# A change to a kernel

A Trainium2 kernel in raw Bass. Each change is traced through the code before it is run; then its result is given, and at the end why.

## The inputs

From the reference program:

~~~python
kernel_name = 'mk_xattn_ffn_d2_seqx_r4_8a31a8'
~~~

The reference program's inputs, by name, type and shape:

~~~text
x: float32 [16, 256, 256]
ctx_768: float32 [16, 256, 192]
mask_BxS_bk0: bool [16, 256]
L0_xattn_q_w: float32 [256, 256]
L0_xattn_q_b: float32 [256]
L0_xattn_kv_w: float32 [192, 512]
L0_xattn_kv_b: float32 [512]
L0_xattn_proj_w: float32 [256, 256]
L0_xattn_proj_b: float32 [256]
L0_ffn_w_gate: float32 [704, 256]
L0_ffn_w_up: float32 [704, 256]
L0_ffn_w_down: float32 [256, 704]
L1_xattn_Wq: float32 [256, 256]
L1_xattn_Wkv: float32 [512, 192]
L1_ffn_ternary_weight: int32 [256, 256]
L1_ffn_bias: float32 [256]
L1_ffn_act_scale: float32 []
~~~

## The kernel

This version passes the check below. Parts that the changes do not touch are left out, as marked.

~~~python
from contextlib import ExitStack
import concourse.bass as bass
from concourse import mybir
F32 = mybir.dt.float32
F16 = mybir.dt.float16
I32 = mybir.dt.int32
U8 = mybir.dt.uint8
ALU = mybir.AluOpType
ACT = mybir.ActivationFunctionType
AX_X = mybir.AxisListType.X
P = 128
B, N, C = 16, 256, 256
CC = 192
H, D = 16, 16
I = 704
BLK = 16
T = N // P
KC = C // P
CK = CC // 2
IC = 6
IP = IC * P
GC = I // 2
HB = 32
ROWS = 4 * D
MROW = 96
MSC = 64.0
SCALE = float(D) ** -0.5
EPS = 1e-5
WS = 64.0
HS = 16.0
LAG = 3
PASSES = B + LAG
MAGIC = 1.5 * 2.0 ** 23
MISC = """V1 CT PX RO0 RO1 HT0h HT0l PK DN0 PQ PV OT0 OT1 HT1h HT1l OX DN1 XI LF PJ QX Q1 K1 FT
          G00 U00 PMa G01 U01 G10 U10 G11 U11 QMa QMb PMb""".split()
SHARED = 3
MAXIMA = [(0, n) for n in range(8)] + [(1, n) for n in range(16)] + [(0, n) for n in range(8, 16)]
assert len(MISC) % SHARED == 0
def fp4_quantize(nc, step, need, src, blocks, sc, f0, f1, r16, hi, lo, gain):
    n = blocks
# ... lines 41 to 71 left out
def two_layers(nc, x, ctx_768, mask, q_w, q_b, kv_w, kv_b, proj_w, proj_b, w_gate, w_up, w_down,
               wq1, wkv1, wt, bias1, act_scale, out):
    q_dram = [nc.dram_tensor(f"q{l}_parts", [2, H, D, N], F16, kind="Internal").ap() for l in (0, 1)]
    k_dram = [nc.dram_tensor(f"k{l}_parts", [2, H, D, N], F16, kind="Internal").ap() for l in (0, 1)]
    mask = mask.bitcast(U8)
    with ExitStack() as ctx:
        sems = {}
        def sem(name):
            if name not in sems:
                sems[name] = ctx.enter_context(nc.semaphore(name))
            return sems[name]
        def sb(name, shape, dt=F32, stack=ctx):
            return stack.enter_context(nc.sbuf_tensor(name, shape, dt))
        banks = ctx.enter_context(nc.psum_tensor("banks", [P, 8, 512], F32))
# ... lines 86 to 89 left out
        w_q1 = sb("w_q1", [P, 2, KC, C], F16)
        w_pj = sb("w_pj", [P, 2, KC, C], F16)
        w_kv0 = sb("w_kv0", [CK + 1, 2, 2, 2 * C], F16)
        w_kv1 = sb("w_kv1", [CK, 2, 2, 2 * C], F16)
# ... lines 94 to 99 left out
        asc = sb("asc", [P, 1])
        asc_inv = sb("asc_inv", [P, 1])
        minus_half = sb("minus_half", [P, T])
        k_parts = [sb(f"k_parts{l}", [P, 2, 2, N], F16) for l in (0, 1)]
        x_in = sb("x_in", [P, T, C])
        c_in = sb("c_in", [P, T, CC])
        ctxT = sb("ctxT", [CK + 1, 2, 2, N], F16)
# ... lines 107 to 111 left out
        x2 = sb("x2", [P, T, C])
# ... lines 113 to 117 left out
        PER = {"x_loaded": 16, "c_loaded": 16, "m_loaded": 16, "scores_ready": 32, "max_taken": 32,
# ... lines 119 to 134 left out
        PER.update((name, 1) for name in once.split())
        with ExitStack() as own:
# ... lines 137 to 188 left out
            def _(pool):
# ... lines 190 to 200 left out
                made = [0]
                def alone(ins):
                    made[0] += 1
                    ins.then_inc(sem("setup_pool"), 1)
                    pool.wait_ge(sem("setup_pool"), made[0])
# ... lines 206 to 211 left out
                    alone(nc.gpsimd.memset(v_aug[l][:, :, :, D:D + 1], 1.0))
                alone(nc.gpsimd.memset(ctxT[:, :, :, :], 0.0))
                alone(nc.gpsimd.memset(k_parts[1][:, :, :, :], 0.0))
                alone(nc.gpsimd.memset(ctxT[CK:CK + 1, 0, 0, :], 1.0))
                for z in (v1_next, xb, x1, x2, hid):
                    alone(nc.gpsimd.memset(z[:, :, :], 0.0))
                alone(nc.gpsimd.memset(oT[:, :, :], 1.0))
# ... lines 219 to 221 left out
            def _(dve):
                chain = [0]
                def step(ins):
                    chain[0] += 1
                    ins.then_inc(sem("setup_chain"), 1)
                    return chain[0]
                def need(n):
                    dve.wait_ge(sem("setup_chain"), n)
                def link(ins):
                    need(step(ins))
                def split(w, nat):
                    link(nc.vector.tensor_copy(w[:, 0, :, :], nat))
                    nc.vector.tensor_tensor(w[:, 1, :, :], nat, w[:, 0, :, :], ALU.subtract)
# ... lines 235 to 307 left out
        q_parts = [sb(f"q_parts{l}", [P, 2, 2, N], F16) for l in (0, 1)]
# ... lines 309 to 313 left out
        o_n = sb("o_n", [P, T, C])
        o_nT = sb("o_nT", [P, 2, KC, N], F16)
        f_y = sb("f_y", [P, T, C])
        f_q = sb("f_q", [P, 2, T, C], F16)
        f_qT = sb("f_qT", [P, 2, KC, N], F16)
        silu = sb("silu", [P, 2, GC])
        full = {n: sb(f"full_{n}", [P, 2, N]) for n in ("K1", "CT", "PX", "PK", "PQ", "OX", "QX", "Q1")}
        f0 = sb("f0", [P, I])
# ... lines 322 to 324 left out
        q_y = sb("q_y", [P, T, C])
        q_yT = sb("q_yT", [P, 2, KC, N], F16)
# ... lines 327 to 330 left out
        l_xT = sb("l_xT", [P, KC, N], F16)
# ... lines 332 to 338 left out
        def ready(eng, name, i, k=None):
            per = PER[name]
            eng.wait_ge(sem(name), i * per + (per if k is None else k))
            if eng is nc.sync:
                settle(eng)
        def before(eng, name, i):
            eng.wait_ge(sem(name), i * PER[name])
            if eng is nc.sync:
                settle(eng)
        def settle(eng):
            eng.sem_inc(sem("settled"), 1)
        def bank_of(name):
            return 5 + MISC.index(name) % SHARED
        def wait_free(eng, name, i):
            at = MISC.index(name)
            ready(eng, f"misc_read{at % SHARED}", i, at // SHARED)
        def filled(ins, name):
            ins.then_inc(sem(f"misc_filled{MISC.index(name) % SHARED}"), 1)
        def wait_filled(eng, name, i):
            at = MISC.index(name)
            ready(eng, f"misc_filled{at % SHARED}", i, at // SHARED + 1)
        def read(ins, name):
            ins.then_inc(sem(f"misc_read{MISC.index(name) % SHARED}"), 1)
        def wait_read(eng, name, i):
            at = MISC.index(name)
            ready(eng, f"misc_read{at % SHARED}", i, at // SHARED + 1)
        O_BANK = 4
        block = ctx.enter_context(nc.Block())
        @block.sync
        def _(sp):
            def store_parts(which, l):
                parts, dram = (q_parts, q_dram) if which == "q" else (k_parts, k_dram)
                sp.dma_start(dram[l].rearrange("c (m h) d t -> (h d) c m t", m=2),
                             parts[l][:, :, :, :]).then_inc(sem(f"{which}_stored{l}"), 16)
            def fill_stack(which, l):
                dram, dst = (q_dram, 0) if which == "q" else (k_dram, 1)
                for s in range(4):
                    c = s // 2 if which == "q" else s % 2
                    sp.dma_start(stacks[l][dst][s * D:(s + 1) * D, :, :],
                                 dram[l][c].rearrange("h d t -> d h t")).then_inc(sem(f"{which}_stack{l}"), 16)
            def load_max(l, f):
                heads = slice("ab".index(f) * H // 2, ("ab".index(f) + 1) * H // 2)
                for c in range(2):
                    sp.dma_start(stacks[l][0][MROW + c:MROW + c + 1, heads, :],
                                 m_T[l]["ab".index(f)][c * H // 2:(c + 1) * H // 2, :]
                                 ).then_inc(sem(f"m_stack{l}{f}"), 16)
            with sp.Fori(1, PASSES + 1) as i:
# ... lines 386 to 399 left out
                ready(sp, "q_part_lo0", i)
                before(sp, "q_stack0", i)
                store_parts("q", 0)
                ready(sp, "k_stored0", i)
                ready(sp, "pv_done", i, 4)
                fill_stack("k", 0)
                ready(sp, "q_stored0", i)
                fill_stack("q", 0)
                wait_read(sp, "LF", i)
                sp.dma_start(out[((i + B - 4) & (B - 1)), :, :].rearrange("(t p) c -> p t c", p=P),
                             res[:, :, :]).then_inc(sem("out_stored"), 16)
                ready(sp, "q_part_lo1", i)
                before(sp, "q_stack1", i)
                store_parts("q", 1)
                ready(sp, "q_stored1", i)
                fill_stack("q", 1)
                wait_read(sp, "PMa", i)
                load_max(0, "a")
                ready(sp, "xb_ready", i)
                sp.dma_start(x_in[:, :, :], x[(i & (B - 1)), :, :].rearrange("(t p) c -> p t c", p=P)
                             ).then_inc(sem("x_loaded"), 16)
                sp.dma_start(c_in[:, :, :], ctx_768[(i & (B - 1)), :, :].rearrange("(t p) c -> p t c", p=P)
                             ).then_inc(sem("c_loaded"), 16)
                for l, f in ((1, "a"), (1, "b"), (0, "b")):
                    wait_read(sp, "PQ"[l] + "M" + f, i)
                    load_max(l, f)
            sp.wait_ge(sem("x_loaded"), 16 * (PASSES + 2))
            sp.wait_ge(sem("c_loaded"), 16 * (PASSES + 2))
            for f in "ab":
# ... lines 429 to 434 left out
        def _(pe):
            def transpose32(name, src, rows, i):
                wait_free(pe, name, i)
                for c in range(2):
                    for t in range(T):
                        last = nc.tensor.transpose(
                            banks[0:rows, bank_of(name), c * N + t * P:c * N + (t + 1) * P],
                            src[:, t, c * rows:(c + 1) * rows], ident[:, :])
                filled(last, name)
            def transpose16(name, srcs, rows, i):
                wait_free(pe, name, i)
                t16 = bank(bank_of(name)).bitcast(F16)
                for n, s in enumerate(srcs):
                    last = nc.tensor.transpose(t16[0:rows, n * P:(n + 1) * P], s, ident16[:, :])
                filled(last, name)
            def product(dst, a, b, chunks):
# ... lines 451 to 453 left out
                return last
            def features(name, w, xT, rows, i):
                wait_free(pe, name, i)
                for m in range(2):
                    last = product(bank(bank_of(name))[:, m * N:(m + 1) * N],
                                   lambda p, c: w[0:rows[c], p, c, m * P:(m + 1) * P],
                                   lambda p, c: xT[0:rows[c], p, c, :], range(2))
                filled(last, name)
            def tokens(name, xT, w, rows, at, i):
                wait_free(pe, name, i)
                for t in range(T):
                    last = product(bank(bank_of(name))[:, t * C:(t + 1) * C],
                                   lambda p, c: xT[0:rows[c], p, c, t * P:(t + 1) * P],
                                   lambda p, c: w[0:rows[c], p, c, at:at + C], range(len(rows)))
                filled(last, name)
            def scores(l, n, i):
                t, pair = n % T, n // T
                at = MAXIMA.index((l, n))
                ready(pe, "max_taken", i, at - 1)
                for k in range(2):
                    h = 2 * pair + k
                    last = nc.tensor.matmul(bank(at % 2)[:, k * N:(k + 1) * N],
                                            stacks[l][0][0:MROW, h, t * P:(t + 1) * P],
                                            stacks[l][1][0:MROW, h, :], start=True, stop=True)
                last.then_inc(sem("scores_ready"), 1)
# ... lines 479 to 485 left out
            def values(l, g, c, i):
# ... lines 487 to 495 left out
                if c == T - 1:
                    last.then_inc(sem("pv_done"), 1)
            def attend(l, g, i, maxima_of=()):
                for j in range(4):
                    if g < 4:
                        scores_t(l, 4 * g + j, i)
                    if j < len(maxima_of):
                        scores(*maxima_of[j], i)
                    if g > 0 and j in (1, 2):
                        values(l, g - 1, j - 1, i)
            def o_rows(name, t, i):
                wait_free(pe, name, i)
                for g in range(4):
                    last = nc.tensor.transpose(bank(bank_of(name))[:, g * P:(g + 1) * P],
                                               oT[:, g, t * P:(t + 1) * P], ident[:, :])
                filled(last, name)
            def hidden_t(t, i):
                for p in range(2):
                    transpose16(f"HT{t}" + "hl"[p], [hq[:, t, p, c * P:(c + 1) * P] for c in range(IC)], P, i)
            def gate_up(t, c, i):
                for name, off in ((f"G{t}{c}", 0), (f"U{t}{c}", I)):
                    wait_free(pe, name, i)
                    last = product(bank(bank_of(name))[:, 0:GC],
                                   lambda p, k: f_qT[:, p, k, t * P:(t + 1) * P],
                                   lambda p, k: w_gu[:, p, k, off + c * GC:off + (c + 1) * GC], range(KC))
                    filled(last, name)
            def max_t(l, f, i):
                ready(pe, f"m_parts_ready{l}{f}", i)
                transpose16("PQ"[l] + "M" + f,
                            [m_parts[l]["ab".index(f)][:, t, :, :].rearrange("p c h -> p (c h)")
                             for t in range(T)], H, i)
            def down(t, i):
                name = f"DN{t}"
                wait_free(pe, name, i)
                filled(product(bank(bank_of(name))[:, 0:C],
                               lambda p, c: hqT[:, p, c, t * P:(t + 1) * P],
                               lambda p, c: w_dn[:, p, c, :], range(IC)), name)
            with pe.Fori(1, PASSES + 1) as i:
                tokens("V1", ctxT, w_kv1, (CK, CK), C, i)
                before(pe, "m_stack0a", i)
                before(pe, "m_stack0b", i)
                attend(0, 0, i)
                ready(pe, "c_loaded", i)
                transpose32("CT", c_in, CK, i)
                ready(pe, "P_y", i)
                transpose32("PX", p_y, P, i)
                before(pe, "o_bank_read", i)
                o_rows("RO0", 0, i)
                o_rows("RO1", 1, i)
                attend(0, 1, i)
                ready(pe, "hq_ready", i, 1)
                hidden_t(0, i)
                attend(0, 2, i)
                ready(pe, "ctxT_lo", i)
                features("PK", w_kv0, ctxT, (CK + 1, CK), i)
                attend(0, 3, i)
                wait_read(pe, "HT0l", i)
                down(0, i)
                ready(pe, "p_yT_lo", i)
                features("PQ", w_q0, p_yT, (P, P), i)
                attend(0, 4, i)
                tokens("PV", ctxT, w_kv0, (CK + 1, CK), C, i)
                ready(pe, "o_bank_read", i, 2)
                o_rows("OT0", 0, i)
                o_rows("OT1", 1, i)
                ready(pe, "hq_ready", i, 2)
                hidden_t(1, i)
                wait_read(pe, "OT1", i)
                transpose32("OX", o_n, P, i)
                wait_read(pe, "HT1l", i)
                down(1, i)
                ready(pe, "l_x_ready", i)
                transpose16("XI", [l_x[:, t, c * P:(c + 1) * P] for c in range(KC) for t in range(T)], P, i)
                wait_read(pe, "XI", i)
                wait_free(pe, "LF", i)
                for t in range(T):
                    for c in range(KC):
                        last = nc.tensor.matmul(bank(bank_of("LF"))[:, t * C:(t + 1) * C],
                                                l_xT[:, c, t * P:(t + 1) * P],
                                                w_t[:, c, :], start=(c == 0), stop=(c == KC - 1))
                filled(last, "LF")
                ready(pe, "o_nT_lo", i)
                tokens("PJ", o_nT, w_pj, (P, P), 0, i)
                ready(pe, "k_stack0", i)
                ready(pe, "q_stack0", i)
                for n in range(4):
                    scores(0, n, i)
                ready(pe, "Q_y", i)
                transpose32("QX", q_y, P, i)
                for n in range(4, 6):
                    scores(0, n, i)
                ready(pe, "q_yT_lo", i)
                features("Q1", w_q1, q_yT, (P, P), i)
                features("K1", w_kv1, ctxT, (CK, CK), i)
                ready(pe, "f_q_ready", i)
                transpose16("FT", [f_q[:, p, t, c * P:(c + 1) * P] for p in range(2) for c in range(KC)
                                   for t in range(T)], P, i)
                for n in range(6, 8):
                    scores(0, n, i)
                wait_read(pe, "FT", i)
                ready(pe, "k_stack1", i)
                for k in range(4):
                    gate_up(k // 2, k % 2, i)
                    if k == 0:
                        max_t(0, "a", i)
                        ready(pe, "q_stack1", i)
                    for n in range(2 * k, 2 * k + 2):
                        scores(1, n, i)
                for n in range(8, 12):
                    scores(1, n, i)
                    if n == 9:
                        max_t(1, "a", i)
                ready(pe, "m_stack1a", i)
                ready(pe, "v_aug1_ready", i)
                attend(1, 0, i, [(1, n) for n in range(12, 16)])
                attend(1, 1, i, [(0, n) for n in range(8, 12)])
                max_t(1, "b", i)
                for n in range(12, 14):
                    scores(0, n, i)
                ready(pe, "m_stack1b", i)
                attend(1, 2, i, [(0, n) for n in range(14, 16)])
                attend(1, 3, i)
                max_t(0, "b", i)
                attend(1, 4, i)
        @block.scalar
        def _(act):
            def exp(l, g, i):
                for h in range(4 * g, 4 * g + 4):
                    at = l * H + h
                    ready(act, "sT_filled", i, at + 1)
                    if h % 4 == 0:
                        ready(act, "pv_done", i, l * 4 + g - 1)
                    nc.scalar.activation(probs[:, h % 8, :], bank(2 + h % 2), ACT.Exp, scale=SCALE
                                         ).then_inc(sem("probs_ready"), 1)
            def copy_o(l, half, i):
                wait_filled(act, "OT1" if l else "RO1", i)
                ready(act, "pv_done", i, 4 * l + 2 * half + 2)
                nc.scalar.activation(oT[:, 2 * half:2 * half + 2, :],
                                     bank(O_BANK).rearrange("p (g n) -> p g n", g=2), ACT.Copy
                                     ).then_inc(sem("o_bank_read"), 1)
            def halves(name, rows=P):
                return banks[0:rows, bank_of(name), :].rearrange("p (c n) -> p c n", c=2)
            def hi_and_full(name, hi, rows, i):
                wait_filled(act, name, i)
                nc.scalar.activation(hi, halves(name, rows), ACT.Copy)
                read(nc.scalar.activation(full[name][0:rows, :, :], halves(name, rows), ACT.Copy), name)
            def copy16(name, dst, src, i):
                wait_filled(act, name, i)
                read(nc.scalar.activation(dst, src(bank(bank_of(name)).bitcast(F16)), ACT.Copy), name)
            def copy_max(l, f, i):
                before(act, f"m_stack{l}{f}", i)
                copy16("PQ"[l] + "M" + f, m_T[l]["ab".index(f)][:, :], lambda b: b[0:H, 0:N], i)
            def hidden_T(t, i):
                for p in range(2):
                    copy16(f"HT{t}" + "hl"[p], hqT[:, p, :, t * P:(t + 1) * P],
                           lambda b: b[:, 0:IP].rearrange("p (c n) -> p c n", c=IC), i)
            def silu_of(t, c, i):
                ready(act, "hid_ready", i, 2 * t + c - 1)
                wait_filled(act, f"G{t}{c}", i)
                read(nc.scalar.activation(silu[:, c, :], bank(bank_of(f"G{t}{c}"))[:, 0:GC], ACT.Silu,
                                          scale=1.0 / WS), f"G{t}{c}")
            with act.Fori(1, PASSES + 1) as i:
                wait_filled(act, "V1", i)
                ready(act, "v_aug1_ready", i)
                read(nc.scalar.activation(v1_next[:, :, :], halves("V1"), ACT.Copy), "V1")
                exp(0, 0, i)
                hi_and_full("CT", ctxT[0:CK, 0, :, :], CK, i)
                hi_and_full("PX", p_yT[:, 0, :, :], P, i)
                exp(0, 1, i)
                hidden_T(0, i)
                exp(0, 2, i)
                copy_o(0, 0, i)
                before(act, "k_stored0", i)
                hi_and_full("PK", k_parts[0][:, 0, :, :], P, i)
                exp(0, 3, i)
                before(act, "q_stored0", i)
                wait_filled(act, "PQ", i)
                for dst in (q_parts[0][:, 0, :, :], full["PQ"]):
                    for m in range(2):
                        ins = nc.scalar.activation(dst[:, m, :], bank(bank_of("PQ"))[:, m * N:(m + 1) * N],
                                                   ACT.Identity, bias=qb[:, m:m + 1])
                read(ins, "PQ")
                copy_o(0, 1, i)
                wait_filled(act, "PV", i)
                read(nc.scalar.activation(v_aug[0][:, :, :, 0:D],
                                          bank(bank_of("PV")).rearrange("p (t h d) -> p t h d", t=T, h=H),
                                          ACT.Copy), "PV")
                hidden_T(1, i)
                hi_and_full("OX", o_nT[:, 0, :, :], P, i)
                copy16("XI", l_xT[:, :, :].rearrange("p c n -> p (c n)"), lambda b: b[:, 0:KC * N], i)
                hi_and_full("QX", q_yT[:, 0, :, :], P, i)
                before(act, "q_stored1", i)
                hi_and_full("Q1", q_parts[1][:, 0, :, :], P, i)
                ready(act, "k_stored1", i)
                hi_and_full("K1", k_parts[1][:, 0, :, :], P, i)
                copy16("FT", f_qT[:, :, :, :].rearrange("p a c n -> p (a c n)"), lambda b: b, i)
                silu_of(0, 0, i)
                copy_max(0, "a", i)
                silu_of(0, 1, i)
                silu_of(1, 0, i)
                silu_of(1, 1, i)
                copy_max(1, "a", i)
                exp(1, 0, i)
                exp(1, 1, i)
                copy_max(1, "b", i)
                exp(1, 2, i)
                copy_o(1, 0, i)
                exp(1, 3, i)
                copy_max(0, "b", i)
                copy_o(1, 1, i)
        @block.gpsimd
        def _(pool):
            def norm(s, dst, i, factor=None):
                x_ = {"P": x_in, "F": x1, "Q": x2, "L": x3}[s]
# ... lines 710 to 727 left out
                for t in range(T):
                    nc.gpsimd.tensor_scalar(dst[:, t, :], x_[:, t, :], neg_mean[s][:, t:t + 1], r[:, t:t + 1],
                                            ALU.add, ALU.mult).then_inc(sem(f"{s}_y"), 1)
            def lo_of(name, lo, hi, rows, ready_name, i):
                wait_read(pool, name, i)
                nc.gpsimd.tensor_tensor(lo, full[name][0:rows, :, :], hi, ALU.subtract
                                        ).then_inc(sem(ready_name), 1)
            with pool.Fori(1, PASSES + 1) as i:
# ... lines 736 to 738 left out
                nc.gpsimd.tensor_copy(v_aug[1][:, :, :, 0:D],
                                      v1_next[:, :, :].rearrange("p t (h d) -> p t h d", h=H)
                                      ).then_inc(sem("v_aug1_ready"), 1)
                lo_of("CT", ctxT[0:CK, 1, :, :], ctxT[0:CK, 0, :, :], CK, "ctxT_lo", i)
                lo_of("PX", p_yT[:, 1, :, :], p_yT[:, 0, :, :], P, "p_yT_lo", i)
                lo_of("PK", k_parts[0][:, 1, :, :], k_parts[0][:, 0, :, :], P, "k_part_lo0", i)
                wait_read(pool, "RO1", i)
                for t in range(T):
                    nc.gpsimd.tensor_tensor(x3[:, t, :], x2[:, t, :], o_n[:, t, :], ALU.add
                                            ).then_inc(sem("x3_ready"), 1)
                lo_of("PQ", q_parts[0][:, 1, :, :], q_parts[0][:, 0, :, :], P, "q_part_lo0", i)
                norm("L", l_y, i, asc_inv[:, 0:1].to_broadcast([P, T]))
                lo_of("OX", o_nT[:, 1, :, :], o_nT[:, 0, :, :], P, "o_nT_lo", i)
                for t in range(T):
                    ins = nc.gpsimd.tensor_tensor(x3b[:, t, :], x3[:, t, :], b1[:, :], ALU.add)
                ins.then_inc(sem("x3b_ready"), 1)
                ready(pool, "m_loaded", i)
                settle(pool)
                nc.gpsimd.tensor_copy(m_f[:, :], m_in[:, :]).then_inc(sem("m_f_ready"), 1)
                ready(pool, "m_f_ready", i)
                norm("Q", q_y, i, m_f[:, :])
                norm("F", f_y, i)
                lo_of("QX", q_yT[:, 1, :, :], q_yT[:, 0, :, :], P, "q_yT_lo", i)
                for t in range(T):
                    ins = nc.gpsimd.tensor_tensor(xb[:, t, :], x_in[:, t, :], pb[:, :], ALU.add)
                ins.then_inc(sem("xb_ready"), 1)
                lo_of("Q1", q_parts[1][:, 1, :, :], q_parts[1][:, 0, :, :], P, "q_part_lo1", i)
                lo_of("K1", k_parts[1][:, 1, :, :], k_parts[1][:, 0, :, :], P, "k_part_lo1", i)
        @block.vector
        def _(dve):
            chain = [0]
            def statistics_of(s, src, t, i):
                nc.vector.bn_stats(stats[s][:, t, :], src[:, t, :]).then_inc(sem(f"{s}_stats"), 1)
                ready(dve, f"{s}_stats", i, t + 1)
                settle(dve)
                nc.vector.bn_aggr(mean_var[s][:, t, :], stats[s][:, t, :]).then_inc(sem(f"{s}_mv"), 1)
            def add_down(t, i):
                wait_filled(dve, f"DN{t}", i)
                read(nc.vector.scalar_tensor_tensor(x2[:, t, :], bank(bank_of(f"DN{t}"))[:, 0:C],
                                                    1.0 / (WS * HS), x1[:, t, :], ALU.mult, ALU.add), f"DN{t}")
                wait_read(dve, f"DN{t}", i)
                statistics_of("Q", x2, t, i)
            def maxima(l, n, i):
                t, pair = n % T, n // T
                at = MAXIMA.index((l, n))
                ready(dve, "scores_ready", i, at + 1)
                nc.vector.tensor_reduce(negmax[l][:, t, 2 * pair:2 * pair + 2],
                                        bank(at % 2).rearrange("p (h k) -> p h k", h=2), AX_X, ALU.max,
                                        negate=True).then_inc(sem("max_taken"), 1)
            def max_parts(l, f, i):
                at = "ab".index(f)
                ready(dve, "max_taken", i, MAXIMA.index((l, 8 * at + 7)) + 1)
                parts, src = m_parts[l][at], negmax[l][:, :, at * H // 2:(at + 1) * H // 2]
                nc.vector.tensor_scalar(parts[:, :, 0, :], src, 1.0 / MSC, None, ALU.mult
                                        ).then_inc(sem(f"m_part_hi{l}{f}"), 1)
                ready(dve, f"m_part_hi{l}{f}", i)
                nc.vector.scalar_tensor_tensor(parts[:, :, 1, :], src, 1.0 / MSC, parts[:, :, 0, :],
                                               ALU.mult, ALU.subtract
                                               ).then_inc(sem(f"m_parts_ready{l}{f}"), 1)
            def outputs(name, t, l, i):
                wait_filled(dve, name, i)
                o = bank(bank_of(name)).rearrange("p (h c) -> p h c", c=HB)
                nc.vector.reciprocal(rsum[:, t, :], o[:, :, D]).then_inc(sem(f"o{l}_rsum"), 1)
                ready(dve, f"o{l}_rsum", i, t + 1)
                read(nc.vector.tensor_tensor(o_n[:, t, :].rearrange("p (h d) -> p h d", h=H), o[:, :, 0:D],
                                             rsum[:, t, :].unsqueeze(2).to_broadcast([P, H, D]), ALU.mult), name)
            def hidden(t, c, i):
                wait_read(dve, f"G{t}{c}", i)
                wait_filled(dve, f"U{t}{c}", i)
                ins = nc.vector.scalar_tensor_tensor(hid[:, t, c * GC:(c + 1) * GC],
                                                     bank(bank_of(f"U{t}{c}"))[:, 0:GC], 1.0 / WS,
                                                     silu[:, c, :], ALU.mult, ALU.mult)
                read(ins, f"U{t}{c}")
                wait_read(dve, f"U{t}{c}", i)
                dve.sem_inc(sem("hid_ready"), 1)
            with dve.Fori(1, PASSES + 1) as i:
                def step(ins):
                    chain[0] += 1
                    ins.then_inc(sem("dve_chain"), 1)
                    return chain[0]
                def need(n):
                    ready(dve, "dve_chain", i, n)
                def quantize_hidden(t):
                    fp4_quantize(nc, step, need, hid[:, t, :], I // BLK, qsc, f0[:, :], f1[:, :], r16[:, :],
                                 hq[:, t, 0, 0:I], hq[:, t, 1, 0:I], HS).then_inc(sem("hq_ready"), 1)
                ready(dve, "x_loaded", i)
                for t in range(T):
                    statistics_of("P", x_in, t, i)
                quantize_hidden(0)
                for t in range(T):
                    outputs(f"RO{t}", t, 1, i)
                quantize_hidden(1)
                ready(dve, "x3_ready", i)
                for t in range(T):
                    statistics_of("L", x3, t, i)
                add_down(0, i)
                for t in range(T):
                    outputs(f"OT{t}", t, 0, i)
                ready(dve, "L_y", i)
                need(step(nc.vector.tensor_scalar(l_y[:, :, :], l_y[:, :, :], MAGIC, -MAGIC, ALU.add, ALU.add)))
                nc.vector.tensor_scalar(l_x[:, :, :], l_y[:, :, :], -127.0, 127.0, ALU.max, ALU.min
                                        ).then_inc(sem("l_x_ready"), 1)
                add_down(1, i)
                wait_filled(dve, "LF", i)
                ready(dve, "x3b_ready", i)
                before(dve, "out_stored", i)
                read(nc.vector.scalar_tensor_tensor(
                    res[:, :, :].rearrange("p t c -> p (t c)"), bank(bank_of("LF")), asc[:, 0:1],
                    x3b[:, :, :].rearrange("p t c -> p (t c)"), ALU.mult, ALU.add), "LF")
                wait_filled(dve, "PJ", i)
                read(nc.vector.tensor_tensor(x1[:, :, :], xb[:, :, :],
                                             bank(bank_of("PJ")).rearrange("p (t c) -> p t c", t=T), ALU.add), "PJ")
                wait_read(dve, "PJ", i)
                for t in range(T):
                    statistics_of("F", x1, t, i)
                for n in range(4):
                    maxima(0, n, i)
                ready(dve, "F_y", i)
                fp4_quantize(nc, step, need, f_y[:, :, :].rearrange("p t c -> p (t c)"), T * C // BLK, qsc,
                             f0[:, 0:T * C], f1[:, 0:T * C], r16[:, 0:T * C],
                             f_q[:, 0, :, :].rearrange("p t c -> p (t c)"),
                             f_q[:, 1, :, :].rearrange("p t c -> p (t c)"), 1.0).then_inc(sem("f_q_ready"), 1)
                for n in range(4, 8):
                    maxima(0, n, i)
                max_parts(0, "a", i)
                for k in range(4):
                    for n in range(2 * k, 2 * k + 2):
                        maxima(1, n, i)
                    if k == 3:
                        max_parts(1, "a", i)
                    hidden(k // 2, k % 2, i)
                for n in range(8, 16):
                    maxima(1, n, i)
                max_parts(1, "b", i)
                for n in range(8, 16):
                    maxima(0, n, i)
                max_parts(0, "b", i)
                assert chain[0] == PER["dve_chain"], chain[0]
_INS = ["x", "ctx_768", "mask_BxS_bk0", "L0_xattn_q_w", "L0_xattn_q_b", "L0_xattn_kv_w", "L0_xattn_kv_b",
        "L0_xattn_proj_w", "L0_xattn_proj_b", "L0_ffn_w_gate", "L0_ffn_w_up", "L0_ffn_w_down", "L1_xattn_Wq",
        "L1_xattn_Wkv", "L1_ffn_ternary_weight", "L1_ffn_bias", "L1_ffn_act_scale"]
def kernel(**inputs):
# ... lines 881 to 886 left out
    for name in _INS:
# ... lines 888 to 893 left out
        args.append(nc.dram_tensor(f"in_{name}", a.shape, _mybir.dt.from_np(a.dtype), kind="ExternalInput").ap())
    args.append(nc.dram_tensor("out_0", (B, N, C), F32, kind="ExternalOutput").ap())
# ... lines 896 to 899 left out
~~~

## The check

Each version is built for the chip and then run in the instruction-level simulator with its race detector on. The run must end, and the outputs must be finite and agree with the reference within bounds. A version can fail by a data race, a semaphore race, a deadlock, NaN or inf, wrong values, a read of memory that it has not written, or a refusal by the build. The simulator fills memory that was never written with NaN and refuses most reads of bytes that still belong to an earlier tile. The race detector takes semaphore waits and drains, with what follows from them, as order. Queue order serves between TensorE's matmuls and transposes, except in the row-tile case below; on another engine it does not order a compute instruction's write after an earlier compute instruction's read, whatever the distance. It also counts as data races, when nothing orders them, two engines on one PSUM bank and 32-partition quadrant, reads included; two matmuls from different row tiles of one tiling mode into one bank and quadrant; and two Pool instructions in which different Q7 cores both read or both write the same 16 partitions, the cores being counted from each operand's start partition. A wait on an engine's compute instruction covers its earlier compute instructions. Most reads of SBUF or PSUM bytes last written under another tensor's name are refused, padding included.

## Change 1, to the kernel above

~~~diff
--- before.py
+++ after.py
@@ -31,10 +31,11 @@
 LAG = 3
 PASSES = B + LAG
 MAGIC = 1.5 * 2.0 ** 23
-MISC = """V1 CT PX RO0 RO1 HT0h HT0l PK DN0 PQ PV OT0 OT1 HT1h HT1l OX DN1 XI LF PJ QX Q1 K1 FT
-          G00 U00 PMa G01 U01 G10 U10 G11 U11 QMa QMb PMb""".split()
+MISC = """V1 CT PX G10 U10 G11 U11 RO0 RO1 HT0h HT0l PK DN0 PQ HT1h HT1l DN1 XI LF PMb QX Q1 K1
+          QMa PV OT0 OT1 OX PJ QMb FT G00 U00 G01 U01 PMa""".split()
+GATES = [(1, 0), (1, 1), (0, 0), (0, 1)]
 SHARED = 3
-MAXIMA = [(0, n) for n in range(8)] + [(1, n) for n in range(16)] + [(0, n) for n in range(8, 16)]
+MAXIMA = [(0, n) for n in range(8, 16)] + [(1, n) for n in range(16)] + [(0, n) for n in range(8)]
 assert len(MISC) % SHARED == 0
 def fp4_quantize(nc, step, need, src, blocks, sc, f0, f1, r16, hi, lo, gain):
     n = blocks
@@ -100,6 +101,7 @@
         asc = sb("asc", [P, 1])
         asc_inv = sb("asc_inv", [P, 1])
         minus_half = sb("minus_half", [P, T])
+        f_qT = sb("f_qT", [P, 2, KC, N], F16)
         k_parts = [sb(f"k_parts{l}", [P, 2, 2, N], F16) for l in (0, 1)]
         x_in = sb("x_in", [P, T, C])
         c_in = sb("c_in", [P, T, CC])
@@ -212,6 +214,7 @@
                     alone(nc.gpsimd.memset(v_aug[l][:, :, :, D:D + 1], 1.0))
                 alone(nc.gpsimd.memset(ctxT[:, :, :, :], 0.0))
                 alone(nc.gpsimd.memset(k_parts[1][:, :, :, :], 0.0))
+                alone(nc.gpsimd.memset(f_qT[:, :, :, :], 0.0))
                 alone(nc.gpsimd.memset(ctxT[CK:CK + 1, 0, 0, :], 1.0))
                 for z in (v1_next, xb, x1, x2, hid):
                     alone(nc.gpsimd.memset(z[:, :, :], 0.0))
@@ -315,7 +318,6 @@
         o_nT = sb("o_nT", [P, 2, KC, N], F16)
         f_y = sb("f_y", [P, T, C])
         f_q = sb("f_q", [P, 2, T, C], F16)
-        f_qT = sb("f_qT", [P, 2, KC, N], F16)
         silu = sb("silu", [P, 2, GC])
         full = {n: sb(f"full_{n}", [P, 2, N]) for n in ("K1", "CT", "PX", "PK", "PQ", "OX", "QX", "Q1")}
         f0 = sb("f0", [P, I])
@@ -400,29 +402,32 @@
                 ready(sp, "q_part_lo0", i)
                 before(sp, "q_stack0", i)
                 store_parts("q", 0)
-                ready(sp, "k_stored0", i)
-                ready(sp, "pv_done", i, 4)
-                fill_stack("k", 0)
-                ready(sp, "q_stored0", i)
-                fill_stack("q", 0)
                 wait_read(sp, "LF", i)
                 sp.dma_start(out[((i + B - 4) & (B - 1)), :, :].rearrange("(t p) c -> p t c", p=P),
                              res[:, :, :]).then_inc(sem("out_stored"), 16)
+                wait_read(sp, "PMb", i)
+                load_max(0, "b")
                 ready(sp, "q_part_lo1", i)
                 before(sp, "q_stack1", i)
                 store_parts("q", 1)
                 ready(sp, "q_stored1", i)
                 fill_stack("q", 1)
-                wait_read(sp, "PMa", i)
-                load_max(0, "a")
+                wait_read(sp, "QMa", i)
+                load_max(1, "a")
+                ready(sp, "k_stored0", i)
+                ready(sp, "q_stored0", i)
+                ready(sp, "pv_done", i, 4)
+                fill_stack("k", 0)
+                fill_stack("q", 0)
+                wait_read(sp, "QMb", i)
+                load_max(1, "b")
                 ready(sp, "xb_ready", i)
                 sp.dma_start(x_in[:, :, :], x[(i & (B - 1)), :, :].rearrange("(t p) c -> p t c", p=P)
                              ).then_inc(sem("x_loaded"), 16)
                 sp.dma_start(c_in[:, :, :], ctx_768[(i & (B - 1)), :, :].rearrange("(t p) c -> p t c", p=P)
                              ).then_inc(sem("c_loaded"), 16)
-                for l, f in ((1, "a"), (1, "b"), (0, "b")):
-                    wait_read(sp, "PQ"[l] + "M" + f, i)
-                    load_max(l, f)
+                wait_read(sp, "PMa", i)
+                load_max(0, "a")
             sp.wait_ge(sem("x_loaded"), 16 * (PASSES + 2))
             sp.wait_ge(sem("c_loaded"), 16 * (PASSES + 2))
             for f in "ab":
@@ -532,40 +537,33 @@
                                lambda p, c: w_dn[:, p, c, :], range(IC)), name)
             with pe.Fori(1, PASSES + 1) as i:
                 tokens("V1", ctxT, w_kv1, (CK, CK), C, i)
-                before(pe, "m_stack0a", i)
-                before(pe, "m_stack0b", i)
-                attend(0, 0, i)
                 ready(pe, "c_loaded", i)
                 transpose32("CT", c_in, CK, i)
                 ready(pe, "P_y", i)
                 transpose32("PX", p_y, P, i)
+                gate_up(1, 0, i)
+                gate_up(1, 1, i)
                 before(pe, "o_bank_read", i)
                 o_rows("RO0", 0, i)
                 o_rows("RO1", 1, i)
-                attend(0, 1, i)
                 ready(pe, "hq_ready", i, 1)
                 hidden_t(0, i)
-                attend(0, 2, i)
                 ready(pe, "ctxT_lo", i)
                 features("PK", w_kv0, ctxT, (CK + 1, CK), i)
-                attend(0, 3, i)
                 wait_read(pe, "HT0l", i)
                 down(0, i)
                 ready(pe, "p_yT_lo", i)
                 features("PQ", w_q0, p_yT, (P, P), i)
-                attend(0, 4, i)
-                tokens("PV", ctxT, w_kv0, (CK + 1, CK), C, i)
-                ready(pe, "o_bank_read", i, 2)
-                o_rows("OT0", 0, i)
-                o_rows("OT1", 1, i)
                 ready(pe, "hq_ready", i, 2)
                 hidden_t(1, i)
-                wait_read(pe, "OT1", i)
-                transpose32("OX", o_n, P, i)
+                for n in range(8, 12):
+                    scores(0, n, i)
                 wait_read(pe, "HT1l", i)
                 down(1, i)
                 ready(pe, "l_x_ready", i)
                 transpose16("XI", [l_x[:, t, c * P:(c + 1) * P] for c in range(KC) for t in range(T)], P, i)
+                for n in range(12, 14):
+                    scores(0, n, i)
                 wait_read(pe, "XI", i)
                 wait_free(pe, "LF", i)
                 for t in range(T):
@@ -574,49 +572,62 @@
                                                 l_xT[:, c, t * P:(t + 1) * P],
                                                 w_t[:, c, :], start=(c == 0), stop=(c == KC - 1))
                 filled(last, "LF")
+                for n in range(14, 16):
+                    scores(0, n, i)
+                max_t(0, "b", i)
+                ready(pe, "Q_y", i)
+                transpose32("QX", q_y, P, i)
+                before(pe, "m_stack0a", i)
+                ready(pe, "m_stack0b", i)
+                attend(0, 0, i)
+                ready(pe, "q_yT_lo", i)
+                features("Q1", w_q1, q_yT, (P, P), i)
+                attend(0, 1, i)
+                features("K1", w_kv1, ctxT, (CK, CK), i)
+                attend(0, 2, i)
+                attend(0, 3, i)
+                ready(pe, "k_stack1", i)
+                ready(pe, "q_stack1", i)
+                scores(1, 0, i)
+                scores(1, 1, i)
+                attend(0, 4, i)
+                for n in range(2, 8):
+                    scores(1, n, i)
+                max_t(1, "a", i)
+                tokens("PV", ctxT, w_kv0, (CK + 1, CK), C, i)
+                ready(pe, "o_bank_read", i, 2)
+                o_rows("OT0", 0, i)
+                o_rows("OT1", 1, i)
+                for n in range(8, 12):
+                    scores(1, n, i)
+                wait_read(pe, "OT1", i)
+                transpose32("OX", o_n, P, i)
+                ready(pe, "m_stack1a", i)
+                ready(pe, "v_aug1_ready", i)
+                attend(1, 0, i, [(1, n) for n in range(12, 16)])
                 ready(pe, "o_nT_lo", i)
                 tokens("PJ", o_nT, w_pj, (P, P), 0, i)
+                max_t(1, "b", i)
+                attend(1, 1, i)
+                ready(pe, "m_stack1b", i)
+                attend(1, 2, i)
+                attend(1, 3, i)
+                attend(1, 4, i)
                 ready(pe, "k_stack0", i)
                 ready(pe, "q_stack0", i)
-                for n in range(4):
-                    scores(0, n, i)
-                ready(pe, "Q_y", i)
-                transpose32("QX", q_y, P, i)
-                for n in range(4, 6):
-                    scores(0, n, i)
-                ready(pe, "q_yT_lo", i)
-                features("Q1", w_q1, q_yT, (P, P), i)
-                features("K1", w_kv1, ctxT, (CK, CK), i)
+                scores(0, 0, i)
+                scores(0, 1, i)
                 ready(pe, "f_q_ready", i)
                 transpose16("FT", [f_q[:, p, t, c * P:(c + 1) * P] for p in range(2) for c in range(KC)
                                    for t in range(T)], P, i)
-                for n in range(6, 8):
+                scores(0, 2, i)
+                scores(0, 3, i)
+                wait_read(pe, "FT", i)
+                gate_up(0, 0, i)
+                for n in range(4, 8):
                     scores(0, n, i)
-                wait_read(pe, "FT", i)
-                ready(pe, "k_stack1", i)
-                for k in range(4):
-                    gate_up(k // 2, k % 2, i)
-                    if k == 0:
-                        max_t(0, "a", i)
-                        ready(pe, "q_stack1", i)
-                    for n in range(2 * k, 2 * k + 2):
-                        scores(1, n, i)
-                for n in range(8, 12):
-                    scores(1, n, i)
-                    if n == 9:
-                        max_t(1, "a", i)
-                ready(pe, "m_stack1a", i)
-                ready(pe, "v_aug1_ready", i)
-                attend(1, 0, i, [(1, n) for n in range(12, 16)])
-                attend(1, 1, i, [(0, n) for n in range(8, 12)])
-                max_t(1, "b", i)
-                for n in range(12, 14):
-                    scores(0, n, i)
-                ready(pe, "m_stack1b", i)
-                attend(1, 2, i, [(0, n) for n in range(14, 16)])
-                attend(1, 3, i)
-                max_t(0, "b", i)
-                attend(1, 4, i)
+                gate_up(0, 1, i)
+                max_t(0, "a", i)
         @block.scalar
         def _(act):
             def exp(l, g, i):
@@ -650,7 +661,7 @@
                     copy16(f"HT{t}" + "hl"[p], hqT[:, p, :, t * P:(t + 1) * P],
                            lambda b: b[:, 0:IP].rearrange("p (c n) -> p c n", c=IC), i)
             def silu_of(t, c, i):
-                ready(act, "hid_ready", i, 2 * t + c - 1)
+                ready(act, "hid_ready", i, GATES.index((t, c)) - 1)
                 wait_filled(act, f"G{t}{c}", i)
                 read(nc.scalar.activation(silu[:, c, :], bank(bank_of(f"G{t}{c}"))[:, 0:GC], ACT.Silu,
                                           scale=1.0 / WS), f"G{t}{c}")
@@ -658,16 +669,13 @@
                 wait_filled(act, "V1", i)
                 ready(act, "v_aug1_ready", i)
                 read(nc.scalar.activation(v1_next[:, :, :], halves("V1"), ACT.Copy), "V1")
-                exp(0, 0, i)
                 hi_and_full("CT", ctxT[0:CK, 0, :, :], CK, i)
                 hi_and_full("PX", p_yT[:, 0, :, :], P, i)
-                exp(0, 1, i)
+                silu_of(1, 0, i)
+                silu_of(1, 1, i)
                 hidden_T(0, i)
-                exp(0, 2, i)
-                copy_o(0, 0, i)
                 before(act, "k_stored0", i)
                 hi_and_full("PK", k_parts[0][:, 0, :, :], P, i)
-                exp(0, 3, i)
                 before(act, "q_stored0", i)
                 wait_filled(act, "PQ", i)
                 for dst in (q_parts[0][:, 0, :, :], full["PQ"]):
@@ -675,34 +683,37 @@
                         ins = nc.scalar.activation(dst[:, m, :], bank(bank_of("PQ"))[:, m * N:(m + 1) * N],
                                                    ACT.Identity, bias=qb[:, m:m + 1])
                 read(ins, "PQ")
+                hidden_T(1, i)
+                copy16("XI", l_xT[:, :, :].rearrange("p c n -> p (c n)"), lambda b: b[:, 0:KC * N], i)
+                copy_max(0, "b", i)
+                hi_and_full("QX", q_yT[:, 0, :, :], P, i)
+                exp(0, 0, i)
+                before(act, "q_stored1", i)
+                hi_and_full("Q1", q_parts[1][:, 0, :, :], P, i)
+                exp(0, 1, i)
+                ready(act, "k_stored1", i)
+                hi_and_full("K1", k_parts[1][:, 0, :, :], P, i)
+                exp(0, 2, i)
+                copy_o(0, 0, i)
+                exp(0, 3, i)
                 copy_o(0, 1, i)
+                copy_max(1, "a", i)
                 wait_filled(act, "PV", i)
                 read(nc.scalar.activation(v_aug[0][:, :, :, 0:D],
                                           bank(bank_of("PV")).rearrange("p (t h d) -> p t h d", t=T, h=H),
                                           ACT.Copy), "PV")
-                hidden_T(1, i)
                 hi_and_full("OX", o_nT[:, 0, :, :], P, i)
-                copy16("XI", l_xT[:, :, :].rearrange("p c n -> p (c n)"), lambda b: b[:, 0:KC * N], i)
-                hi_and_full("QX", q_yT[:, 0, :, :], P, i)
-                before(act, "q_stored1", i)
-                hi_and_full("Q1", q_parts[1][:, 0, :, :], P, i)
-                ready(act, "k_stored1", i)
-                hi_and_full("K1", k_parts[1][:, 0, :, :], P, i)
-                copy16("FT", f_qT[:, :, :, :].rearrange("p a c n -> p (a c n)"), lambda b: b, i)
-                silu_of(0, 0, i)
-                copy_max(0, "a", i)
-                silu_of(0, 1, i)
-                silu_of(1, 0, i)
-                silu_of(1, 1, i)
-                copy_max(1, "a", i)
                 exp(1, 0, i)
+                copy_max(1, "b", i)
                 exp(1, 1, i)
-                copy_max(1, "b", i)
                 exp(1, 2, i)
                 copy_o(1, 0, i)
                 exp(1, 3, i)
-                copy_max(0, "b", i)
                 copy_o(1, 1, i)
+                copy16("FT", f_qT[:, :, :, :].rearrange("p a c n -> p (a c n)"), lambda b: b, i)
+                silu_of(0, 0, i)
+                silu_of(0, 1, i)
+                copy_max(0, "a", i)
         @block.gpsimd
         def _(pool):
             def norm(s, dst, i, factor=None):
@@ -741,14 +752,13 @@
                                       ).then_inc(sem("v_aug1_ready"), 1)
                 lo_of("CT", ctxT[0:CK, 1, :, :], ctxT[0:CK, 0, :, :], CK, "ctxT_lo", i)
                 lo_of("PX", p_yT[:, 1, :, :], p_yT[:, 0, :, :], P, "p_yT_lo", i)
-                lo_of("PK", k_parts[0][:, 1, :, :], k_parts[0][:, 0, :, :], P, "k_part_lo0", i)
                 wait_read(pool, "RO1", i)
                 for t in range(T):
                     nc.gpsimd.tensor_tensor(x3[:, t, :], x2[:, t, :], o_n[:, t, :], ALU.add
                                             ).then_inc(sem("x3_ready"), 1)
+                lo_of("PK", k_parts[0][:, 1, :, :], k_parts[0][:, 0, :, :], P, "k_part_lo0", i)
                 lo_of("PQ", q_parts[0][:, 1, :, :], q_parts[0][:, 0, :, :], P, "q_part_lo0", i)
                 norm("L", l_y, i, asc_inv[:, 0:1].to_broadcast([P, T]))
-                lo_of("OX", o_nT[:, 1, :, :], o_nT[:, 0, :, :], P, "o_nT_lo", i)
                 for t in range(T):
                     ins = nc.gpsimd.tensor_tensor(x3b[:, t, :], x3[:, t, :], b1[:, :], ALU.add)
                 ins.then_inc(sem("x3b_ready"), 1)
@@ -757,13 +767,14 @@
                 nc.gpsimd.tensor_copy(m_f[:, :], m_in[:, :]).then_inc(sem("m_f_ready"), 1)
                 ready(pool, "m_f_ready", i)
                 norm("Q", q_y, i, m_f[:, :])
+                lo_of("QX", q_yT[:, 1, :, :], q_yT[:, 0, :, :], P, "q_yT_lo", i)
+                lo_of("Q1", q_parts[1][:, 1, :, :], q_parts[1][:, 0, :, :], P, "q_part_lo1", i)
+                lo_of("K1", k_parts[1][:, 1, :, :], k_parts[1][:, 0, :, :], P, "k_part_lo1", i)
+                lo_of("OX", o_nT[:, 1, :, :], o_nT[:, 0, :, :], P, "o_nT_lo", i)
                 norm("F", f_y, i)
-                lo_of("QX", q_yT[:, 1, :, :], q_yT[:, 0, :, :], P, "q_yT_lo", i)
                 for t in range(T):
                     ins = nc.gpsimd.tensor_tensor(xb[:, t, :], x_in[:, t, :], pb[:, :], ALU.add)
                 ins.then_inc(sem("xb_ready"), 1)
-                lo_of("Q1", q_parts[1][:, 1, :, :], q_parts[1][:, 0, :, :], P, "q_part_lo1", i)
-                lo_of("K1", k_parts[1][:, 1, :, :], k_parts[1][:, 0, :, :], P, "k_part_lo1", i)
         @block.vector
         def _(dve):
             chain = [0]
@@ -825,54 +836,57 @@
                 for t in range(T):
                     statistics_of("P", x_in, t, i)
                 quantize_hidden(0)
+                hidden(1, 0, i)
+                hidden(1, 1, i)
                 for t in range(T):
                     outputs(f"RO{t}", t, 1, i)
                 quantize_hidden(1)
                 ready(dve, "x3_ready", i)
+                add_down(0, i)
                 for t in range(T):
                     statistics_of("L", x3, t, i)
-                add_down(0, i)
-                for t in range(T):
-                    outputs(f"OT{t}", t, 0, i)
+                for n in range(8, 12):
+                    maxima(0, n, i)
+                add_down(1, i)
                 ready(dve, "L_y", i)
                 need(step(nc.vector.tensor_scalar(l_y[:, :, :], l_y[:, :, :], MAGIC, -MAGIC, ALU.add, ALU.add)))
                 nc.vector.tensor_scalar(l_x[:, :, :], l_y[:, :, :], -127.0, 127.0, ALU.max, ALU.min
                                         ).then_inc(sem("l_x_ready"), 1)
-                add_down(1, i)
+                for n in range(12, 16):
+                    maxima(0, n, i)
+                max_parts(0, "b", i)
                 wait_filled(dve, "LF", i)
                 ready(dve, "x3b_ready", i)
                 before(dve, "out_stored", i)
                 read(nc.vector.scalar_tensor_tensor(
                     res[:, :, :].rearrange("p t c -> p (t c)"), bank(bank_of("LF")), asc[:, 0:1],
                     x3b[:, :, :].rearrange("p t c -> p (t c)"), ALU.mult, ALU.add), "LF")
+                for n in range(8):
+                    maxima(1, n, i)
+                max_parts(1, "a", i)
+                for t in range(T):
+                    outputs(f"OT{t}", t, 0, i)
+                for n in range(8, 16):
+                    maxima(1, n, i)
+                max_parts(1, "b", i)
                 wait_filled(dve, "PJ", i)
                 read(nc.vector.tensor_tensor(x1[:, :, :], xb[:, :, :],
                                              bank(bank_of("PJ")).rearrange("p (t c) -> p t c", t=T), ALU.add), "PJ")
                 wait_read(dve, "PJ", i)
                 for t in range(T):
                     statistics_of("F", x1, t, i)
-                for n in range(4):
-                    maxima(0, n, i)
                 ready(dve, "F_y", i)
                 fp4_quantize(nc, step, need, f_y[:, :, :].rearrange("p t c -> p (t c)"), T * C // BLK, qsc,
                              f0[:, 0:T * C], f1[:, 0:T * C], r16[:, 0:T * C],
                              f_q[:, 0, :, :].rearrange("p t c -> p (t c)"),
                              f_q[:, 1, :, :].rearrange("p t c -> p (t c)"), 1.0).then_inc(sem("f_q_ready"), 1)
-                for n in range(4, 8):
+                for n in range(6):
+                    maxima(0, n, i)
+                hidden(0, 0, i)
+                for n in range(6, 8):
                     maxima(0, n, i)
                 max_parts(0, "a", i)
-                for k in range(4):
-                    for n in range(2 * k, 2 * k + 2):
-                        maxima(1, n, i)
-                    if k == 3:
-                        max_parts(1, "a", i)
-                    hidden(k // 2, k % 2, i)
-                for n in range(8, 16):
-                    maxima(1, n, i)
-                max_parts(1, "b", i)
-                for n in range(8, 16):
-                    maxima(0, n, i)
-                max_parts(0, "b", i)
+                hidden(0, 1, i)
                 assert chain[0] == PER["dve_chain"], chain[0]
 _INS = ["x", "ctx_768", "mask_BxS_bk0", "L0_xattn_q_w", "L0_xattn_q_b", "L0_xattn_kv_w", "L0_xattn_kv_b",
         "L0_xattn_proj_w", "L0_xattn_proj_b", "L0_ffn_w_gate", "L0_ffn_w_up", "L0_ffn_w_down", "L1_xattn_Wq",
~~~

### Trace

1. The hunks in order.
 - `MISC` and `MAXIMA` are reordered and `GATES` is added. This touches banks 5–7, score banks 0/1 and the `misc_*` counts.
 - `f_qT`, already on the outer stack, is now allocated before the setup and gains a zero memset.
 - sync: the layer 0 stack fills move after `load_max(1, "a")`, and each `load_max` has its own place.
 - TensorE, ScalarE, Pool and VectorE: gates (1,c) move to the start of the pass, `attend(0, ..)` to the middle, `scores(0, 8..15)` to early in the pass and `scores(0, 0..7)` to its end. `silu_of` waits by `GATES.index`.

2. `MISC` positions: V1 0, CT 1, PX 2, G10 3, U10 4, G11 5, U11 6, RO0 7, RO1 8, HT0h 9, HT0l 10, PK 11, DN0 12, PQ 13, HT1h 14, HT1l 15, DN1 16, XI 17, LF 18, PMb 19, QX 20, Q1 21, K1 22, QMa 23, PV 24, OT0 25, OT1 26, OX 27, PJ 28, QMb 29, FT 30, G00 31, U00 32, G01 33, U01 34, PMa 35. That is 36 names, 12 per bank. The TensorE block fills them in exactly this order. `wait_free` at position p asks for 12i + p//3 reads of its bank, the read of p-3. Reads of one bank are therefore serialized even when ScalarE and VectorE alternate, which also answers a semaphore race on `misc_read`.

3. `MAXIMA`: (0,8..15) sit at 0–7, (1,n) at 8–23, (0,0..7) at 24–31. TensorE issues 8–11, 12–13, 14–15 of layer 0, then layer 1 in order, then 0–7, and VectorE takes the same order. `scores` at `at` waits 32i+at-1, so the bank's last user has been read. At pass 1 `at`=0 the wait is 31, below the prior pass's full 32.

4. Does a half of the maxima get mixed up? Part b reads only heads 8–15 of `negmax`, after count 8; part a of layer 0 waits for 32; layer 1 uses 16 and 24. Each count matches its own last maximum.

5. Pipeline meaning. Layer 0 stacks are filled in pass i after `pv_done` 4, and `scores(0, 0..7)` follow `ready(k_stack0)` and `ready(q_stack0)`. Pass i+1 computes 8–15 from the same stacks and then attends, before its own fill. The max rows for a arrive at the end of pass i (`before(pe, "m_stack0a", i)` in the next pass), and those for b in pass i+1 (`ready(pe, "m_stack0b", i)`). These agree on one batch. `PV` still follows `attend(0, 4)`, so `v_aug[0]` serves the next pass as before.

6. Gates. (0,c) run at the end of pass i, (1,c) at the start of i+1 from the same `f_qT`; FT overwrites `f_qT` only after its own fill, later on TensorE. In pass 1 `f_qT` is zero from the memset under that name, so `hid[:,1]` becomes zero. `quantize_hidden(1)` follows `hidden(1, 1, i)`, whose `wait_read` covers the write. `quantize_hidden(0)` reads row 0 from the previous pass, closed by `wait_read` on U01.

7. `silu` slots. `hid_ready` counts per pass are (1,0),(1,1),(0,0),(0,1). `silu_of(1,0)` needs 4i-1, meaning (0,0) of the prior pass was read; (1,1) needs 4i; (0,0) needs 4i+1; (0,1) needs 4i+2. Each is the last reader of the same `silu[:, c]`.

8. Deadlock, first third. VectorE `hidden(1,0)` needs G10 read: ScalarE has V1, CT, PX first, and PX needs only P statistics, issued earlier by VectorE. PK (11) needs RO1 read and `ctxT_lo`. HT1l (15) needs DN0 read; `add_down(0)` needs `x3_ready`, which needs RO1. `down(1)` precedes `l_x_ready` on TensorE, and VectorE does `add_down(1)` before `l_x`. `scores` 8–11 need maxima that stand before `add_down(1)`. No cycle.

9. Middle. PMb is filled before QX and ScalarE copies it before QX, so sync can load b. Before that sync waits for the LF read; VectorE reaches it after `max_parts(0, "b")`, whose scores 14–15 are issued straight after LF. Then Q1 (21) needs LF read, K1 (22) needs PMb read. ScalarE's order `exp(0,0)`, Q1, `exp(0,1)`, K1, `exp(0,2)` mirrors TensorE's. `scores(1,2)` (at 10) needs maximum 8, which stands after LF on VectorE. Closed.

10. Late middle. OT1 (26) needs QMa read; ScalarE copies QMa after `copy_o(0,1)`, for which `attend(0,4)` is already issued. `scores(1,10)` at 18 needs 17 maxima, beyond OT1 on VectorE; both OT fills precede it on TensorE. PJ needs `o_nT_lo`, which Pool now does after the K1 lo part and before `norm("F")`. QMb needs OT1 read and is issued before `attend(1,1)`, just as ScalarE copies it before `exp(1,1)`. `m_stack1b` follows the layer 0 fills on sync, and those need only `pv_done` 4 and finished stores.

11. End. `f_q_ready` comes after PJ, F statistics and `F_y`. `scores(0,2)` at 26 needs 25 maxima, after quantization on VectorE but after FT on TensorE. `scores(0,7)` at 31 needs 30, supplied by `range(6)`; `hidden(0,0)`, `maxima` 6–7, then PMa complete it. PMa (35) needs U00 read. No cycle.

12. Does delayed data get overwritten? `x2[:,0]` is rewritten after `x3_ready`, still waited before `add_down(0)`. `o_n` from OT follows `x3_ready`; RO of the next pass follows the OX transposes. `xb` is rewritten after `norm("F")`, which follows the PJ read, provided the unseen `norm` lines wait on F statistics as its input requires.

13. Pool now goes from `norm("F")` and `xb` directly to the next pass with no lo part between. Scratch shared inside `norm` would need an order. The next `P_mv` depends on `x_loaded`, that on `xb_ready`, a Pool increment later than `norm("F")`; a wait covers earlier ones.

14. DMA writes against reads. Fill of `stacks[0]` follows `pv_done` 4, which covers scores 8–15. Fill of the layer 1 queries follows `q_part_lo1`, which hangs on Q1 filled after all of the previous `attend(1)`. `load_max` writes rows 96–97 only, while `scores` reads 0:96. Each `m_T` copy has its `before` wait. The Trainium skill's DMA page says only the full increment means landed data, and the waits here use full multiples.

15. `probs` and `oT`: `exp(0,0)` waits 8i-1, `exp(1,0)` 8i+3; the attend order 0 then 1 is unchanged. `copy_o(0, ..)` waits RO1 and `copy_o(1, ..)` waits OT1, both kept. `before(o_bank_read)` still precedes RO and all `values`.

16. Space: `f_qT` is 2·2·256·2 = 2048 bytes per partition, unchanged in the loop and 2 KiB more in setup. The total cannot be formed. Pass 1 reads of `stacks[0]` by `scores(0, 8..15)` hit a tensor that `attend(0,0)` already read in pass 1 of the passing version; its setup lines, the first sync lines, `scores_t` and `values` are left out.

17. Forecast: no printed line gives a fault. The riskiest new access is `gate_up(1, ..)` reading `f_qT` across the pass boundary, closed by the zero memset for pass 1 and afterwards by `wait_read(pe, "FT", i)`. A pass is expected; the residual risk lies in the unseen sync waits and setup space.

Verdict before the run: it passes the check (chance of passing: 84 in 100).

### Result

The version passed the check.

## Why change 1 passed

A near version failed with a data race:

~~~text
RaceCondition: Single-core race (core 0)
WRITE(x2) without proper synchronization with prior op READ(x2) which is Pool instruction #46, but this WRITE is only synchronized with Pool instructions through #43.
Prior Instruction I-1669 :  PL TensorTensor wait:S[misc_read2]>=R[Pool_tmp_1666] out=[dt.float32@x3_set:[[512, 128], [1, 256]]] in=[dt.float32@x2_set:[[512, 128], [1, 256]], dt.float32@o_n_set:[[512, 128], [1, 256]]] op=AluOpType.add  update:S[x3_ready]++1
[cut]
~~~

From that version to this one:

~~~diff
--- before.py
+++ after.py
@@ -753,9 +753,9 @@
                 lo_of("CT", ctxT[0:CK, 1, :, :], ctxT[0:CK, 0, :, :], CK, "ctxT_lo", i)
                 lo_of("PX", p_yT[:, 1, :, :], p_yT[:, 0, :, :], P, "p_yT_lo", i)
-                lo_of("PK", k_parts[0][:, 1, :, :], k_parts[0][:, 0, :, :], P, "k_part_lo0", i)
                 wait_read(pool, "RO1", i)
                 for t in range(T):
                     nc.gpsimd.tensor_tensor(x3[:, t, :], x2[:, t, :], o_n[:, t, :], ALU.add
                                             ).then_inc(sem("x3_ready"), 1)
+                lo_of("PK", k_parts[0][:, 1, :, :], k_parts[0][:, 0, :, :], P, "k_part_lo0", i)
                 lo_of("PQ", q_parts[0][:, 1, :, :], q_parts[0][:, 0, :, :], P, "q_part_lo0", i)
                 norm("L", l_y, i, asc_inv[:, 0:1].to_broadcast([P, T]))
@@ -842,6 +842,6 @@
                     outputs(f"RO{t}", t, 1, i)
                 quantize_hidden(1)
+                ready(dve, "x3_ready", i)
                 add_down(0, i)
-                ready(dve, "x3_ready", i)
                 for t in range(T):
                     statistics_of("L", x3, t, i)
~~~

The easiest place to break is `x2`. Pool computes `x3[:, t, :]` from `x2[:, t, :]`, the previous pass's rows, and VectorE then overwrites `x2` in `add_down`. Change 1 moves `add_down(0, i)` ahead of `statistics_of("L", x3, t, i)`, but leaves `ready(dve, "x3_ready", i)` above it. That wait takes the Pool adds as finished before either half of `x2` is written. It cannot hang: Pool waits for the read of RO1, which `outputs` performs earlier on VectorE.

The near version had `add_down(0, i)` above that wait. The message names a write of `x2` against the Pool add that reads it and increments `x3_ready`: Pool instruction #46, with order known only through #43. The writer's id is cut; likely it is `add_down(0, i)`. Its DN0 wait reaches back through TensorE only to `ready(pe, "ctxT_lo", i)`, so #43 is likely the CT lo subtraction. Filling DN0 does not depend on `x3`.

Moving the PK `lo_of` changes only Pool's order and adds no wait on VectorE. Hunk 2 decides. The rule, a write after another engine's read needs a wait, comes from the message; the architecture page also calls unsynchronized access a hazard. The kernel before change 1 had the same wait, before its L statistics and `add_down(0, i)`.

The trace in hindsight. The forecast was right. Step 12 decided it: "`x2[:,0]` is rewritten after `x3_ready`, still waited before `add_down(0)`", exactly the line whose displacement raced in the near version. Step 8 supplied the absence of a cycle there. 

Step 17 ranked `f_qT` across the pass boundary as riskiest; the near run shows that `x2` was at least as exposed.

Step 12's `xb` remark and step 13 rested on left-out `norm` lines; step 16 rested on left-out setup and on `scores_t`. The pass settles, for the simulator and the build, the doubts on space, on `norm` scratch and on first-pass reads of `stacks[0]`. No chip run is shown.

To carry over. When an in-place update moves ahead of other work on its engine, check that the wait for the other engine's last read of the old value still stands above the write, and that the wait does not itself depend on that update.
